# A change to a kernel

A Trainium2 kernel in Tile for eight cores. Each change is traced through the code before it is run; then its result is given, and at the end why.

## The inputs

From the reference program:

~~~python
kernel_name = 'mk_sandwich_d1_jaxref_r8_2fe901'
~~~

The reference program's inputs, by name, type and shape, before any split over the cores:

~~~text
L0_attn_x: bfloat16 [1, 2048, 128]
L0_attn_Wq: bfloat16 [128, 128]
L0_attn_Wk: bfloat16 [128, 128]
L0_attn_Wv: bfloat16 [128, 128]
L0_attn_gq: bfloat16 [8]
L0_attn_gk: bfloat16 [8]
L0_attn_Wo: bfloat16 [128, 128]
L0_attn_bo: bfloat16 [128]
L0_attn_ln_w: bfloat16 [128]
L0_attn_ln_b: bfloat16 [128]
L0_ffn_ln_gamma: bfloat16 [128]
L0_ffn_ln_beta: bfloat16 [128]
L0_ffn_router_w: bfloat16 [128, 8]
L0_ffn_gate_up_w: bfloat16 [8, 128, 1024]
L0_ffn_down_w: bfloat16 [8, 512, 128]
L0_ffn_shared_gate_up_w: bfloat16 [128, 256]
L0_ffn_shared_down_w: bfloat16 [128, 128]
~~~

## The kernel

This version passes the check below. Lines that stand in the diff are not repeated here, as marked.

~~~python
import math
import numpy as np
import concourse.bass as bass
import concourse.tile as tile
from concourse import mybir
F32 = mybir.dt.float32
BF16 = mybir.dt.bfloat16
F16 = mybir.dt.float16
ACT = mybir.ActivationFunctionType
ALU = mybir.AluOpType
AX = mybir.AxisListType
NCORES = 8
D = 128
H = 16
HD = 8
TOK = 256
NT = TOK // 128
THRESH = 0.29514
SHARP = 15.0
EPS = 1e-5
E = 8
F = 512
FC = F // 128
# ... lines 24 to 31 stand in the diff
    nc = tc.nc
    out = outs[0]
    pid = nc.vector.partition_id()
    NG = len(GROUPS)
    eye = np.eye(128, dtype=np.float16)
    hm = np.zeros((128, H, 32), np.float16)
    for p in range(128):
        hm[p, p // HD, :] = 1.0
    rep = np.zeros((128, 128), np.float16)
    for p in range(128):
        rep[p % HD, p] = 1.0
    iot = np.tile(np.arange(E, dtype=np.float16), (128, 1))
# ... lines 44 to 49 stand in the diff
        tc.sbuf_pool(name="sig", bufs=7) as sgp,
        tc.psum_pool(name="ps_s", bufs=3) as ps_s,
        tc.psum_pool(name="ps_m", bufs=1) as ps_m,
        tc.sbuf_pool(name="gath", bufs=1) as gp,
        tc.manual_schedule(engines={mybir.EngineType.PE, mybir.EngineType.Activation, mybir.EngineType.DVE, mybir.EngineType.Pool}),
    ):
        x_sb = cst.tile([128, NT, D], BF16, name="x_sb")
        nc.sync.dma_start(out=x_sb[:], in_=ins["L0_attn_x"][0].rearrange("(n p) d -> p n d", p=128))
        ident = cst.tile([128, 128], F16, name="ident")
        nc.scalar.dma_start(out=ident[:], in_=eye_d[:])
        wall = cst.tile([128, 3, D], BF16, name="wall")
        nc.sync.dma_start(out=wall[:, 1, :], in_=ins["L0_attn_Wk"][:, :])
        nc.scalar.dma_start(out=wall[:, 0, :], in_=ins["L0_attn_Wq"][:, :])
        lnwb = cst.tile([128, 2], BF16, name="lnwb")
        nc.sync.dma_start(out=lnwb[:, 0:1], in_=ins["L0_attn_ln_w"][:].rearrange("(p o) -> p o", o=1))
        nc.sync.dma_start(out=lnwb[:, 1:2], in_=ins["L0_attn_ln_b"][:].rearrange("(p o) -> p o", o=1))
        consts = cst.tile([128, 256 + H * 32 + E], F16, name="consts")
        nc.sync.dma_start(out=consts[:], in_=c16_d[:])
        nc.sync.dma_start(out=wall[:, 2, :], in_=ins["L0_attn_Wv"][:, :])
        rep_t = consts[0:HD, 0:128]
        hmask = consts[:, 128 : 128 + H * 32].rearrange("p (h q) -> p h q", h=H)
        iota = consts[:, 128 + H * 32 : 128 + H * 32 + E]
        cen_t = consts[:, 128 + H * 32 + E :]
        g8 = cst.tile([HD, 2], BF16, name="g8")
        nc.gpsimd.dma_start(out=g8[:, 0:1], in_=ins["L0_attn_gq"][:].rearrange("(p o) -> p o", o=1))
        nc.gpsimd.dma_start(out=g8[:, 1:2], in_=ins["L0_attn_gk"][:].rearrange("(p o) -> p o", o=1))
        mhalf = cst.tile([128, 1], F32, name="mhalf")
        nc.gpsimd.memset(mhalf[:], -0.5)
        ones = cst.tile([128, 512], F16, name="ones")
        nc.vector.memset(ones[:], 1.0)
# ... lines 80 to 86 stand in the diff
        nc.scalar.activation(out=warm[:], in_=ones[:, 0:1], func=ACT.Sqrt)
        idle_ps = ps_m.tile([128, 512], F32, name="idle_ps", tag="acc")
        def keep_warm(k, ps=None):
            for _ in range(k):
                nc.tensor.matmul(idle_ps[:] if ps is None else ps, lhsT=ones[:, 0:128], rhs=ones[:], start=True, stop=True, skip_group_check=True)
        keep_warm(7)
        st = wk.tile([128, NT, 6], F32, name="st")
        mv = cst.tile([128, NT, 2], F32, name="mv")
        xch = wk.tile([128, NT, D], F16, name="xch")
        for n in range(NT):
            nc.vector.bn_stats(out=st[:, n, :], in_=x_sb[:, n, :])
        for n in range(NT):
            nc.vector.bn_aggr(out=mv[:, n, :], in_=st[:, n, :])
        va = wk.tile([128, 2, NT], F32, name="va")
        nc.vector.tensor_scalar(out=va[:, 1, :], in0=mv[:, :, 1], scalar1=1.0 + EPS, scalar2=EPS * EPS, op0=ALU.mult, op1=ALU.add)
        nc.vector.tensor_scalar(out=va[:, 0, :], in0=mv[:, :, 1], scalar1=EPS, scalar2=None, op0=ALU.add)
        sd = wk.tile([128, 2, NT], F32, name="sd")
        nc.scalar.activation(out=sd[:], in_=va[:], func=ACT.Sqrt)
        rs = cst.tile([128, 2, NT], F32, name="rs")
        nc.vector.reciprocal(out=rs[:], in_=sd[:])
        for n in range(NT):
            nc.vector.tensor_scalar(out=xch[:, n, :], in0=x_sb[:, n, :], scalar1=mv[:, n, 0:1], scalar2=rs[:, 1, n : n + 1], op0=ALU.subtract, op1=ALU.mult)
        rv = wk.tile([128, NT], F32, name="rv")
        nc.vector.tensor_tensor(out=rv[:], in0=rs[:, 0, :], in1=sd[:, 1, :], op=ALU.mult)
        xT_ps = ps_s.tile([128, NT, 128], F16, name="xT_ps", tag="s")
        xT = wk.tile([128, NT, 128], F16, name="xT")
        xTs = wk.tile([128, NT, 128], F16, name="xTs")
        for n in range(NT):
            nc.tensor.transpose(xT_ps[:, n, :], xch[:, n, :], ident[:])
        keep_warm(1)
        for n in range(NT):
            nc.vector.tensor_scalar(out=xTs[:, n, :], in0=xT_ps[:, n, :], scalar1=lnwb[:, 0:1], scalar2=lnwb[:, 1:2], op0=ALU.mult, op1=ALU.add)
        nc.scalar.copy(out=xT[:], in_=xT_ps[:])
        qk_ps = ps_s.tile([128, NT, 512], F32, name="qk_ps", tag="s")
        for n in range(NT):
            nc.tensor.matmul(qk_ps[:, n, 0 : 2 * D], lhsT=xTs[:, n, :], rhs=wall[:, 0:2, :], start=True, stop=True)
        vg_ps = ps_s.tile([128, 2, 512], F32, name="vg_ps", tag="s")
        for n in range(NT):
            nc.tensor.matmul(vg_ps[:, 0, n * D : (n + 1) * D], lhsT=xT[:, n, :], rhs=wall[:, 2, :], start=True, stop=True)
        nc.tensor.matmul(vg_ps[:, 0, NT * D : NT * D + 2], lhsT=rep_t, rhs=g8[:], start=True, stop=True)
        gcol = cst.tile([128, 2], F32, name="gcol")
        keep_warm(4)
        qT = cst.tile([128, TOK], F16, name="qT")
        sq = wk.tile([128, NT, 2 * H, HD], F32, name="sq")
        ss = wk.tile([128, NT, 2 * H], F32, name="ss")
        nrm = wk.tile([128, NT, 2 * H], F32, name="nrm")
# ... lines 133 to 141 stand in the diff
                in0=qT[:, n * 128 + p0 : n * 128 + p0 + m].rearrange("p (o a q) -> p o a q", o=1, q=32).to_broadcast([128, h1 - h0, a, 32]),
                in1=hmask[:, h0:h1, :].unsqueeze(2).to_broadcast([128, h1 - h0, a, 32]),
                op=ALU.mult,
            )
        v_sb = wk.tile([128, NT, D], F32, name="v_sb")
        bd = cst.tile([128, 2, H, HD], F16, name="bd")
        def l2_scale(n):
            nc.vector.scalar_tensor_tensor(
                out=qkh[:, n],
                in0=rn[:, n, :].unsqueeze(2).to_broadcast([128, 2 * H, HD]),
                scalar=1e12,
                in1=qk_ps[:, n, 0 : 2 * D].rearrange("p (h d) -> p h d", d=HD),
                op0=ALU.min,
                op1=ALU.mult,
            )
        def l2_transpose(n):
            qkT_ps = ps_m.tile([128, 2, 128], F16, name="qkT_ps", tag="m")
            for t in (0, 1):
                nc.tensor.transpose(qkT_ps[:, t, :], qkh[:, n, t * H : (t + 1) * H, :].rearrange("p h d -> p (h d)"), ident[:])
            return qkT_ps
        def l2_copy(n, qkT_ps):
            nc.vector.tensor_copy(out=qT[:, n * 128 : (n + 1) * 128], in_=qkT_ps[:, 0, :])
            nc.vector.tensor_copy(out=mine[:, n * 128 : (n + 1) * 128], in_=qkT_ps[:, 1, :])
        for n in range(NT):
            nc.scalar.activation(out=sq[:, n].rearrange("p a b -> p (a b)"), in_=qk_ps[:, n, 0 : 2 * D], func=ACT.Square)
            nc.vector.tensor_reduce(out=ss[:, n, :], in_=sq[:, n], axis=AX.X, op=ALU.add)
        nc.scalar.copy(out=gcol[:], in_=vg_ps[:, 0, NT * D : NT * D + 2])
        for n in range(NT):
            nc.scalar.activation(out=nrm[:, n, :], in_=ss[:, n, :], func=ACT.Sqrt)
        nc.scalar.activation(out=dummy[:], in_=nrm[:, NT - 1, 0:1], func=ACT.Sigmoid)
        nc.vector.reciprocal(out=rn[:, 0, :], in_=nrm[:, 0, :])
        l2_scale(0)
        t0_ps = l2_transpose(0)
        keep_warm(2)
        nc.vector.reciprocal(out=rn[:, 1, :], in_=nrm[:, 1, :])
        l2_copy(0, t0_ps)
# ... lines 178 to 183 stand in the diff
            nc.gpsimd.tensor_scalar(out=bd[:, t], in0=hmask[:, :, 0:HD], scalar1=gcol[:, t : t + 1], scalar2=None, op0=ALU.mult)
        flags = {"started": False}
# ... lines 186 to 192 stand in the diff
        def emit_s(u):
            g, cols = u
            ps = ps_s.tile([128, 2, 512], F32, name="s_ps", tag="s")
            q = qmg[g][:].rearrange("p h q -> p (h q)")
            for k, (j, n, c) in enumerate(cols):
                nc.tensor.matmul(ps[:, k, :], lhsT=kv[j][:, n * 128 : (n + 1) * 128], rhs=q[:, c : c + 512], start=True, stop=True)
            sg = sgp.tile([128, 2, 512], F16, name="sg")
            nc.scalar.activation(out=sg[:], in_=ps[:], func=ACT.Sigmoid, bias=-SHARP * THRESH, scale=SHARP)
# ... lines 201 to 214 stand in the diff
                        stop=True,
                        skip_group_check=True,
                    )
                    flags["started"] = True
        EARLY = 3
        sched = []
        for g in range(EARLY):
            sched += [(u, False) for u in unit_list(g, [0])]
        NEARLY = len(sched)
        for g in range(NG):
            us = unit_list(g, range(0 if g >= EARLY else 1, NCORES))
            sched += [(u, i == len(us) - 1) for i, u in enumerate(us)]
        pend = []
        def push_s(i):
            u, last = sched[i]
# ... lines 230 to 245 stand in the diff
                emit_av(pu, psg)
        last_copy = None
        for j in range(1, NCORES):
            t = cst.tile([128, 2 * TOK], F16, name=f"kv{j}")
            last_copy = nc.vector.tensor_copy(out=t[:], in_=every[:, bass.ds((pid + j) % NCORES, 1), :].rearrange("p o f -> p (o f)"))
            kv[j] = t
        def later(d):
            tc.add_manual_dep(d.ins, last_copy.ins.name, mybir.DependencyInfo(mybir.DependencyClass.Sync, mybir.DependencyReason.DATA), reason="after the gather")
        def load(shape, src, name, dt=BF16):
# ... lines 255 to 272 stand in the diff
        later(nc.sync.dma_start(out=gbb[:, 1:2], in_=ins["L0_ffn_ln_beta"][:].rearrange("(p o) -> p o", o=1)))
        rw = load([128, E], ins["L0_ffn_router_w"][:, :], "rw")
        sgu = load([128, 256], ins["L0_ffn_shared_gate_up_w"][:, :], "sgu")
        sdn = load([128, D], ins["L0_ffn_shared_down_w"][:, :], "sdn")
        guw = cst.tile([128, E, 2 * F], BF16, name="guw")
        dnw = cst.tile([128, E, FC, D], BF16, name="dnw")
# ... lines 279 to 366 stand in the diff
            r1 = wk.tile([128, 1], F32, name="r1", tag="r1")
            nc.gpsimd.tensor_tensor(out=r1[P], in0=s[P, 0:1], in1=mhalf[P], op=ALU.pow)
            yield
            yield
            yield
            v2 = wk.tile([128, 2], F32, name="v2", tag="v2")
            nc.vector.scalar_tensor_tensor(out=v2[P, 0:1], in0=r1[P], scalar=-EPS * (1.0 + EPS), in1=s[P, 1:2], op0=ALU.mult, op1=ALU.add)
            nc.vector.scalar_tensor_tensor(out=v2[P, 1:2], in0=v2[P, 0:1], scalar=r1[P], in1=var1[P, n : n + 1], op0=ALU.mult, op1=ALU.add)
            r2 = wk.tile([128, 1], F32, name="r2", tag="r2")
            nc.gpsimd.tensor_tensor(out=r2[P], in0=v2[P, 1:2], in1=mhalf[P], op=ALU.pow)
            x1c = wk.tile([128, D], F32, name="x1c", tag=f"x1c{g}", bufs=1)
            nc.vector.scalar_tensor_tensor(out=x1c[P], in0=a[P, 0:D], scalar=r1[P], in1=xc[P, n, :], op0=ALU.mult, op1=ALU.add)
            yield
            yield
            yield
            xb = wk.tile([128, D], F16, name="xb", tag="xb")
            nc.vector.tensor_scalar(out=xb[P], in0=x1c[P], scalar1=r2[P], scalar2=None, op0=ALU.mult)
            yield
            bT_ps = ps_m.tile([128, 128], F16, name="bT_ps", tag="m")
            nc.tensor.transpose(bT_ps[:, :m], xb[P], ident[P, p0 : p0 + m])
            warm_up(2)
            bT = wk.tile([128, 128], F16, name="bT", tag=f"bT{g}", bufs=1)
            nc.vector.tensor_scalar(out=bT[:, :m], in0=bT_ps[:, :m], scalar1=gbb[:, 0:1], scalar2=gbb[:, 1:2], op0=ALU.mult, op1=ALU.add)
            yield
            yield
            combT = wk.tile([128, E, 128], F16, name="bTc", tag=f"bTc{g}", bufs=1)
            def gate_mm(gu, es):
                nf = FC if es[0] < E else 1
                for k, e in enumerate(es):
                    for f in range(nf):
                        lw = guw[:, e, f * 128 : (f + 1) * 128] if e < E else sgu[:, 0:128]
                        o = (k * nf + f) * m
                        nc.tensor.matmul(gu[:, 0, o : o + m], lhsT=lw, rhs=bT[:, :m], start=True, stop=True)
            def up_mm(gu, es):
                nf = FC if es[0] < E else 1
                for k, e in enumerate(es):
                    for f in range(nf):
                        lw = guw[:, e, F + f * 128 : F + (f + 1) * 128] if e < E else sgu[:, 128:256]
                        o = (k * nf + f) * m
                        nc.tensor.matmul(gu[:, 1, o : o + m], lhsT=lw, rhs=combT[:, e, :m] if e < E else bT[:, :m], start=True, stop=True)
            def sigma(gu, w):
# ... lines 408 to 415 stand in the diff
            def h_part(gu, b, w):
                h = wk.tile([128, 512], BF16, name="h", tag=f"h{g}", bufs=5)
                nc.vector.scalar_tensor_tensor(out=h[:, :w], in0=b[:, :w], scalar=10.0 * SIG10, in1=gu[:, 1, :w], op0=ALU.min, op1=ALU.mult)
                return h
            def router():
                l_ps = ps_m.tile([128, E], F32, name="l_ps", tag="m")
                nc.tensor.matmul(l_ps[P], lhsT=bT[:, :m], rhs=rw[:], start=True, stop=True)
                mx = wk.tile([128, 8], F32, name="mx", tag="mx")
                nc.vector.max(out=mx[P], in_=l_ps[P])
                ix = wk.tile([128, 8], mybir.dt.uint32, name="ix", tag="ix")
                nc.vector.max_index(out=ix[P], in_max=mx[P], in_values=l_ps[P])
                ixf = wk.tile([128, 2], F32, name="ixf", tag="ixf")
                nc.vector.tensor_copy(out=ixf[P], in_=ix[P, 0:2])
                return mx, ixf
            def router_weights(mx, ixf):
                w2 = wk.tile([128, 2], F32, name="w2", tag="w2")
                nc.scalar.activation(out=w2[P, 0:1], in_=mx[P, 1:2], func=ACT.Sigmoid, bias=mx[P, 0:1], scale=-1.0)
                nc.scalar.activation(out=w2[P, 1:2], in_=mx[P, 0:1], func=ACT.Sigmoid, bias=mx[P, 1:2], scale=-1.0)
                cm = wk.tile([128, 2, E], F32, name="cm", tag="cm")
                for i in range(2):
                    nc.vector.tensor_scalar(out=cm[P, i], in0=iota[P], scalar1=ixf[P, i : i + 1], scalar2=w2[P, i : i + 1], op0=ALU.is_equal, op1=ALU.mult)
                comb = wk.tile([128, E], F16, name="comb", tag="comb")
                nc.vector.tensor_tensor(out=comb[P], in0=cm[P, 0], in1=cm[P, 1], op=ALU.add)
                return comb
            def spread(comb):
                cb = ps_m.tile([128, 512], F32, name="cb", tag="m")
                for e in range(E):
                    nc.tensor.matmul(
                        cb[:, e * m : (e + 1) * m], lhsT=comb[P, e : e + 1].to_broadcast([m, 128]), rhs=ident[P, p0 : p0 + m], start=True, stop=True
                    )
                nc.vector.tensor_tensor(
                    out=combT[:, :, :m],
                    in0=cb[:, : E * m].rearrange("p (e q) -> p e q", e=E),
                    in1=bT[:, :m].rearrange("p (o q) -> p o q", o=1).to_broadcast([128, E, m]),
                    op=ALU.mult,
# ... lines 451 to 470 stand in the diff
                sgm = sigma(gu, width(batches[0]))
# ... lines 472 to 533 stand in the diff
            nc.tensor.matmul(f_ps[P], lhsT=yT[:, :m], rhs=cen_t, start=True, stop=True)
            f = wk.tile([128, D + 1], F32, name="f", tag=f"f{g}", bufs=1)
            nc.gpsimd.memset(f[P, D:], math.sqrt(EPS * D))
            nc.vector.tensor_copy(out=f[P, 0:D], in_=f_ps[P])
            s3 = wk.tile([128, 1], F32, name="s3", tag="s3")
            junk2 = wk.tile([128, D + 1], F32, name="junk2", tag="junk2")
            nc.vector.scalar_tensor_tensor(out=junk2[P], in0=f[P], scalar=1.0 / D, in1=f[P], op0=ALU.mult, op1=ALU.mult, accum_out=s3[P])
            r3 = wk.tile([128, 1], F32, name="r3", tag="r3")
            nc.gpsimd.tensor_tensor(out=r3[P], in0=s3[P], in1=mhalf[P], op=ALU.pow)
            xr = wk.tile([128, D], F32, name="xr", tag=f"xr{g}", bufs=1)
            nc.vector.tensor_scalar(out=xr[P], in0=x1c[P], scalar1=mv[P, n, 0:1], scalar2=None, op0=ALU.add)
            yield
            yield
            yield
            nc.vector.scalar_tensor_tensor(out=fin[P, n, :], in0=f[P, 0:D], scalar=r3[P], in1=xr[P], op0=ALU.mult, op1=ALU.add)
            yield
            ev = evs[g]
            k = cc.remote_dma_broadcast_einops(ev[:], fin[P, n, :], remote_sem=cc.sems[1 + g], repeat="R p f -> S p R f")
            cc.wait_inc(cc.sems[1 + g], k, acquire=[ev[:]])
            nc.sync.dma_start(out=out[0].rearrange("(r t) d -> t r d", r=NCORES)[n * 128 + p0 : n * 128 + p0 + m], in_=ev[:])
        running = [setup()]
        def step():
            for r in list(running):
                if next(r, "end") == "end":
                    running.remove(r)
        def pop_av():
            pu, psg, pl = pend.pop(0)
            emit_av(pu, psg)
            if pl:
                r = rest(pu[0], pu[0] == NG - 1)
                next(r)
                running.append(r)
        hold = 0
        for i in range(NEARLY, len(sched)):
            push_s(i)
            step()
            if hold:
                hold -= 1
            elif len(pend) > 2:
                pop_av()
                if sched[i - len(pend)][1]:
                    hold = 2
                elif len(pend) > 2:
                    pop_av()
            step()
        while pend:
            pop_av()
        while running:
            step()
        ccm.__exit__(None, None, None)
~~~

## The check

Each version is built for the chip and then run in the instruction-level simulator with its race detector on. The run must end, and the outputs must be finite and agree with the reference within bounds. A version can fail by a data race, a semaphore race, a deadlock, NaN or inf, wrong values, a read of memory that it has not written, or a refusal by the build. The simulator fills memory that was never written with NaN and refuses most reads of bytes that still belong to an earlier tile. Tile gives a tile its slot at its first write; tiles of one tag take their slots in the order in which the code first writes them, while other ready work may be reordered; a deadlock over slots is found when the kernel is built. The race detector takes semaphore waits and drains, with what follows from them, as order. Queue order serves between TensorE's matmuls and transposes, except in the row-tile case below; on another engine it does not order a compute instruction's write after an earlier compute instruction's read, whatever the distance. It also counts as data races, when nothing orders them, two engines on one PSUM bank and 32-partition quadrant, reads included; two matmuls from different row tiles of one tiling mode into one bank and quadrant; and two Pool instructions in which different Q7 cores both read or both write the same 16 partitions, the cores being counted from each operand's start partition. A wait on an engine's compute instruction covers its earlier compute instructions. Most reads of SBUF or PSUM bytes last written under another tensor's name are refused, padding included.

## Change 1, to the kernel above

~~~diff
--- before.py
+++ after.py
@@ -24,8 +24,9 @@
 SIG10 = 1.0 / (1.0 + math.exp(-10.0))
 SIGM10 = 1.0 / (1.0 + math.exp(10.0))
 ALL = [list(range(NCORES))]
-GROUPS = [(0, 0, 64), (0, 64, 64), (1, 0, 64), (1, 64, 32), (1, 96, 32)]
-SLOTS = 4
+GROUPS = [(0, 0), (0, 64), (1, 0), (1, 64)]
+M = 64
+HPM = 128 // M
 def input_shard_spec():
     return {"L0_attn_x": (None, ("core_a", "core_b", "hbm"), None)}
 def kernel(tc, ins, outs):
@@ -44,6 +45,11 @@
     cen = (np.eye(128) - 1.0 / 128.0).astype(np.float16)
     eye_d = nc.inline_tensor(eye, name="eye_table")
     c16_d = nc.inline_tensor(np.concatenate([rep, hm.reshape(128, -1), iot, cen], axis=1), name="c16_table")
+    pos = np.zeros((128, HPM), np.float32)
+    for p in range(128):
+        pos[p, (p // HD) % HPM] = 1.0
+    c32 = np.concatenate([pos, np.full((128, 1), math.sqrt(EPS * D)), np.ones((128, 64))], axis=1).astype(np.float32)
+    c32_d = nc.inline_tensor(c32, name="c32_table")
     with (
         tc.sbuf_pool(name="const", bufs=1) as cst,
         tc.sbuf_pool(name="work", bufs=2) as wk,
@@ -80,7 +86,7 @@
         mine = gp.tile([128, 2 * TOK], F16, name="mine")
         every = gp.tile([128, NCORES, 2 * TOK], F16, name="every")
         fin = gp.tile([128, NT, D], BF16, name="fin")
-        evs = [gp.tile([m, NCORES, D], BF16, name=f"ev{g}") for g, (n, p0, m) in enumerate(GROUPS)]
+        evs = [gp.tile([M, NCORES, D], BF16, name=f"ev{g}") for g, (n, p0) in enumerate(GROUPS)]
         ccm = tc.collective(replica_groups=ALL, shared_outs=[every[:]] + [e[:] for e in evs], sems=1 + NG)
         cc = ccm.__enter__()
         warm = wk.tile([128, 1], F32, name="warm")
@@ -133,9 +139,10 @@
         rn = wk.tile([128, NT, 2 * H], F32, name="rn")
         qkh = wk.tile([128, NT, 2 * H, HD], F16, name="qkh")
         dummy = wk.tile([128, 1], F32, name="dummy")
-        qmg = [cst.tile([128, H, m], F16, name=f"qm{g}") for g, (n, p0, m) in enumerate(GROUPS)]
+        qmg = [cst.tile([128, H, M], F16, name=f"qm{g}") for g, (n, p0) in enumerate(GROUPS)]
         def make_qm(g, h0, h1):
-            n, p0, m = GROUPS[g]
+            n, p0 = GROUPS[g]
+            m = M
             a = m // 32
             nc.vector.tensor_tensor(
                 out=qmg[g][:, h0:h1, :].rearrange("p h (a q) -> p h a q", q=32),
@@ -178,6 +185,7 @@
         make_qm(0, 0, 8)
         make_qm(0, 8, 16)
         l2_scale(1)
+        make_qm(1, 0, 8)
         for n in range(NT):
             nc.scalar.activation(out=v_sb[:, n, :], in_=vg_ps[:, 0, n * D : (n + 1) * D], func=ACT.Copy, scale=rv[:, n : n + 1])
         for t in (1, 0):
@@ -186,7 +194,7 @@
         accs = {}
         kv = [mine] + [None] * (NCORES - 1)
         def unit_list(g, js):
-            m = GROUPS[g][2]
+            m = M
             kts = [(j, n) for j in js for n in range(NT)]
             cols = [(j, n, c) for j, n in kts for c in range(0, H * m, 512)]
             return [(g, cols[i : i + 2]) for i in range(0, len(cols), 2)]
@@ -201,14 +209,14 @@
             return sg
         def emit_av(u, sg):
             g, cols = u
-            m = GROUPS[g][2]
+            m = M
             w = HD * (128 // m)
             acc = accs["acc"]
             for k, (j, n, c) in enumerate(cols):
                 for b in range(4):
                     i = c // 128 + b
                     nc.tensor.matmul(
-                        acc[:, g % SLOTS, i * w : (i + 1) * w],
+                        acc[:, g, i * w : (i + 1) * w],
                         lhsT=sg[:, k, b * 128 : (b + 1) * 128],
                         rhs=kv[j][:, TOK + n * 128 + i * w : TOK + n * 128 + (i + 1) * w],
                         start=not flags["started"],
@@ -230,16 +238,17 @@
             pend.append((u, emit_s(u), last))
         push_s(0)
         t1_ps = l2_transpose(1)
+        push_s(1)
         l2_copy(1, t1_ps)
+        make_qm(1, 8, 16)
         for n in range(NT):
             nc.tensor.matmul(vg_ps[:, 1, n * D : (n + 1) * D], lhsT=mine[:, n * 128 : (n + 1) * 128], rhs=bd[:, 1].rearrange("p h d -> p (h d)"), start=True, stop=True)
         nc.vector.tensor_tensor(out=mine[:, TOK:], in0=vg_ps[:, 1, 0 : NT * D], in1=v_sb[:].rearrange("p n d -> p (n d)"), op=ALU.mult)
         inc = cc.remote_dma_broadcast_einops(every[:], mine[:], remote_sem=cc.sems[0], repeat="R p f -> S p R f")
         cc.wait_inc(cc.sems[0], inc, acquire=[every[:]])
-        accs["acc"] = ps_m.tile([128, SLOTS, D], F32, name="acc", tag="acc")
-        make_qm(1, 0, H)
+        accs["acc"] = ps_m.tile([128, NG, D], F32, name="acc", tag="acc")
         make_qm(2, 0, H)
-        for i in range(1, NEARLY):
+        for i in range(2, NEARLY):
             push_s(i)
             if len(pend) > 2:
                 pu, psg, pl = pend.pop(0)
@@ -255,18 +264,8 @@
             t = cst.tile(shape, dt, name=name)
             later(nc.sync.dma_start(out=t[:], in_=src))
             return t
-        hpms = sorted({128 // m for _, _, m in GROUPS})
-        wor = {}
-        for hpm in hpms:
-            wt = cst.tile([128 // hpm, hpm, D], BF16, name=f"wor{hpm}")
-            for i in range(H // hpm):
-                later(
-                    nc.sync.dma_start(
-                        out=wt[i * HD : (i + 1) * HD, :, :],
-                        in_=ins["L0_attn_Wo"][i * hpm * HD : (i + 1) * hpm * HD, :].rearrange("(hh d) o -> d hh o", hh=hpm),
-                    )
-                )
-            wor[hpm] = wt
+        wo = load([128, D], ins["L0_attn_Wo"][:, :], "wo")
+        c32_t = load([128, HPM + 65], c32_d[:], "c32", F32)
         bob = load([128, D], ins["L0_attn_bo"][:].partition_broadcast(128), "bob")
         gbb = cst.tile([128, 2], BF16, name="gbb")
         later(nc.sync.dma_start(out=gbb[:, 0:1], in_=ins["L0_ffn_ln_gamma"][:].rearrange("(p o) -> p o", o=1)))
@@ -279,88 +278,76 @@
         for e in range(E):
             later(nc.sync.dma_start(out=guw[:, e, :], in_=ins["L0_ffn_gate_up_w"][e]))
             later(nc.sync.dma_start(out=dnw[:, e, :, :], in_=ins["L0_ffn_down_w"][e].rearrange("(c p) d -> p c d", p=128)))
-        wog, bdp, gTg = {}, {}, []
+        gMg = []
         xc = cst.tile([128, NT, D], F32, name="xc")
         var1 = cst.tile([128, NT], F32, name="var1")
-        boch = cst.tile([1, D], F16, name="boch")
-        boc = cst.tile([128, D], F32, name="boc")
+        boc = cst.tile([128, D + 1], F32, name="boc")
+        woc = cst.tile([128, D], F16, name="woc")
         def setup():
             yield
             for n in range(NT):
                 nc.vector.tensor_scalar(out=xc[:, n, :], in0=x_sb[:, n, :], scalar1=mv[:, n, 0:1], scalar2=None, op0=ALU.subtract)
-            for hpm in hpms:
-                bdp[hpm] = cst.tile([128, hpm, H // hpm, HD], F16, name=f"bdp{hpm}")
-                nc.vector.tensor_copy(out=bdp[hpm][:], in_=bd[:, 0].rearrange("p (i hh) d -> p hh i d", hh=hpm))
-            yield
             nc.vector.tensor_scalar(out=var1[:], in0=mv[:, :, 1], scalar1=1.0 + EPS, scalar2=1.0 + EPS + EPS * EPS, op0=ALU.mult, op1=ALU.add)
-            for g, (n, p0, m) in enumerate(GROUPS):
-                yield
-                yield
-                hpm = 128 // m
+            for _ in range(6):
+                yield
+            wom = wk.tile([128, 2], F32, name="wom")
+            nc.vector.tensor_reduce(out=wom[:, 0:1], in_=wo[:], axis=AX.X, op=ALU.add)
+            nc.vector.tensor_reduce(out=wom[:, 1:2], in_=bob[:], axis=AX.X, op=ALU.add)
+            nc.vector.tensor_scalar(out=wom[:], in0=wom[:], scalar1=1.0 / D, scalar2=None, op0=ALU.mult)
+            nc.vector.tensor_scalar(out=woc[:], in0=wo[:], scalar1=wom[:, 0:1], scalar2=None, op0=ALU.subtract)
+            nc.vector.tensor_scalar(out=boc[:, 0:D], in0=bob[:], scalar1=wom[:, 1:2], scalar2=None, op0=ALU.subtract)
+            nc.vector.tensor_copy(out=boc[:, D:], in_=c32_t[:, HPM : HPM + 1])
+            for g, (n, p0) in enumerate(GROUPS):
                 if g >= EARLY:
                     make_qm(g, 0, H)
-                gt_ps = ps_m.tile([128, 128], F32, name="gt_ps", tag="m")
-                gT = cst.tile([m, hpm, m], F32, name=f"gT{g}")
-                for hh in range(hpm):
-                    nc.tensor.matmul(
-                        gt_ps[:m, hh * m : (hh + 1) * m],
-                        lhsT=bdp[hpm][:, hh].rearrange("p i d -> p (i d)"),
-                        rhs=qT[:, n * 128 + p0 : n * 128 + p0 + m],
-                        start=True,
-                        stop=True,
-                    )
-                nc.vector.tensor_copy(out=gT[:].rearrange("p a b -> p (a b)"), in_=gt_ps[:m, :])
-                gTg.append(gT)
-            for _ in range(8):
-                yield
-            for hpm in hpms:
-                p = 128 // hpm
-                wom = wk.tile([128, hpm], F32, name="wom", tag=f"wom{hpm}")
-                nc.vector.tensor_reduce(out=wom[:p], in_=wor[hpm][:], axis=AX.X, op=ALU.add)
-                nc.vector.tensor_scalar(out=wom[:p], in0=wom[:p], scalar1=1.0 / D, scalar2=None, op0=ALU.mult)
-                wt = cst.tile([p, hpm, D], F16, name=f"wog{hpm}")
-                nc.vector.tensor_tensor(out=wt[:], in0=wor[hpm][:], in1=wom[:p].unsqueeze(2).to_broadcast([p, hpm, D]), op=ALU.subtract)
-                wog[hpm] = wt
-            bom = wk.tile([128, 1], F32, name="bom")
-            nc.vector.tensor_reduce(out=bom[:], in_=bob[:], axis=AX.X, op=ALU.add)
-            nc.vector.tensor_scalar(out=bom[:], in0=bom[:], scalar1=1.0 / D, scalar2=None, op0=ALU.mult)
-            nc.vector.tensor_scalar(out=boc[:], in0=bob[:], scalar1=bom[:], scalar2=None, op0=ALU.subtract)
-            nc.vector.tensor_copy(out=boch[:], in_=boc[0:1, :])
+                yield
+                yield
+                gt_ps = ps_m.tile([128, M], F32, name="gt_ps", tag="m")
+                nc.tensor.matmul(gt_ps[:], lhsT=bd[:, 0].rearrange("p h d -> p (h d)"), rhs=qT[:, n * 128 + p0 : n * 128 + p0 + M], start=True, stop=True)
+                gM = cst.tile([128, HPM, M], F32, name=f"gM{g}")
+                for hh in range(HPM):
+                    nc.vector.tensor_scalar(out=gM[:, hh, :], in0=gt_ps[:], scalar1=c32_t[:, hh : hh + 1], scalar2=None, op0=ALU.mult)
+                gMg.append(gM)
         def rest(g, tail):
-            n, p0, m = GROUPS[g]
-            hpm = 128 // m
+            n, p0 = GROUPS[g]
+            m = M
             P = slice(p0, p0 + m)
             acc = accs["acc"]
-            cg = wk.tile([128, m], F16, name="cg", tag="cg")
-            for hh in range(hpm):
-                nc.vector.tensor_copy(
-                    out=cg[hh * m : (hh + 1) * m, :].rearrange("p (i d) -> p i d", d=HD),
-                    in_=acc[hh * m : (hh + 1) * m, g % SLOTS, :].rearrange("p (i hh d) -> p hh i d", hh=hpm, d=HD)[:, hh],
-                )
-            if g + SLOTS < NG:
-                nc.vector.memset(acc[:, g % SLOTS, :], 0.0)
+            cg = wk.tile([128, D], F16, name="cg", tag="cg")
+            nc.vector.tensor_copy(out=cg[:], in_=acc[:, g, :])
+            nc.vector.memset(acc[:, g, 0:m], 0.0)
+            yield
             yield
             yield
             def warm_up(k):
                 if tail:
-                    keep_warm(k, acc[:].rearrange("p a b -> p (a b)"))
+                    gw = ps_s.tile([128, 512], F32, name="idle2_ps", tag="s")
+                    keep_warm(k, gw[:])
             cT_ps = ps_m.tile([128, 128], F16, name="cT_ps", tag="m")
-            nc.tensor.transpose(cT_ps[:m, :], cg[:], ident[:])
-            cT = wk.tile([128, hpm, m], F16, name="cT", tag="cT")
-            nc.vector.tensor_tensor(out=cT[:m], in0=cT_ps[:m, :].rearrange("p (a b) -> p a b", a=hpm), in1=gTg[g][:], op=ALU.mult)
+            nc.tensor.transpose(cT_ps[:], cg[:], ident[:])
+            cT = wk.tile([128, HPM, m], F16, name="cT", tag="cT")
+            nc.vector.tensor_tensor(out=cT[:], in0=cT_ps[:].rearrange("p (a b) -> p a b", a=HPM), in1=gMg[g][:], op=ALU.mult)
             warm_up(2)
             yield
             yield
-            a_ps = ps_m.tile([128, D], F32, name="a_ps", tag="m")
-            for hh in range(hpm):
-                nc.tensor.matmul(a_ps[P, :], lhsT=cT[:m, hh, :], rhs=wog[hpm][:, hh, :], start=hh == 0, stop=hh == hpm - 1)
+            a_ps = ps_m.tile([128, D + 1], F32, name="a_ps", tag="m")
+            if tail:
+                nc.tensor.matmul(a_ps[P, :], lhsT=c32_t[0:1, HPM + 1 : HPM + 1 + m], rhs=boc[0:1, :], start=True, stop=False)
+            for hh in range(HPM):
+                nc.tensor.matmul(a_ps[P, 0:D], lhsT=cT[:, hh, :], rhs=woc[:], start=hh == 0 and not tail, stop=hh == HPM - 1)
             warm_up(6)
-            a = wk.tile([128, D + 1], F32, name="a", tag=f"a{g}", bufs=1)
-            nc.gpsimd.memset(a[P, D:], math.sqrt(EPS * D))
-            nc.vector.tensor_tensor(out=a[P, 0:D], in0=a_ps[P, :], in1=boc[P], op=ALU.add)
+            if tail:
+                a = a_ps
+            else:
+                a = wk.tile([128, D + 1], F32, name="a", tag=f"a{g}", bufs=1)
+                nc.gpsimd.memset(a[P, D:], math.sqrt(EPS * D))
+                nc.vector.tensor_tensor(out=a[P, 0:D], in0=a_ps[P, 0:D], in1=boc[P, 0:D], op=ALU.add)
             s = wk.tile([128, 2], F32, name="s12", tag=f"s12{g}", bufs=1)
             junk = wk.tile([128, 2, D + 1], F32, name="junk", tag="junk")
-            nc.vector.scalar_tensor_tensor(out=junk[P, 0], in0=a[P], scalar=1.0 / D, in1=a[P], op0=ALU.mult, op1=ALU.mult, accum_out=s[P, 0:1])
+            if tail:
+                nc.scalar.activation(out=junk[P, 0], in_=a[P], func=ACT.Square, scale=1.0 / math.sqrt(D), accum_out=s[P, 0:1])
+            else:
+                nc.vector.scalar_tensor_tensor(out=junk[P, 0], in0=a[P], scalar=1.0 / D, in1=a[P], op0=ALU.mult, op1=ALU.mult, accum_out=s[P, 0:1])
             nc.vector.scalar_tensor_tensor(
                 out=junk[P, 1, 0:D], in0=a[P, 0:D], scalar=2.0 * (1.0 + EPS) / D, in1=xc[P, n, :], op0=ALU.mult, op1=ALU.mult, accum_out=s[P, 1:2]
             )
@@ -408,8 +395,8 @@
                 sgm = wk.tile([128, 512], F16, name="sgm", tag=f"sgm{g}", bufs=3)
                 nc.scalar.activation(out=sgm[:, :w], in_=gu[:, 0, :w], func=ACT.Sigmoid)
                 return sgm
-            def b_part(gu, sgm, w):
-                nc.vector.tensor_scalar(out=sgm[:, :w], in0=sgm[:, :w], scalar1=SIGM10, scalar2=None, op0=ALU.max)
+            def b_part(gu, sgm, w, eng=None):
+                (eng or nc.vector).tensor_scalar(out=sgm[:, :w], in0=sgm[:, :w], scalar1=SIGM10, scalar2=None, op0=ALU.max)
                 b = wk.tile([128, 512], F16, name="b", tag="b", bufs=4)
                 nc.vector.scalar_tensor_tensor(out=b[:, :w], in0=gu[:, 0, :w], scalar=-10.0, in1=sgm[:, :w], op0=ALU.max, op1=ALU.mult)
                 return b
@@ -451,20 +438,26 @@
                 )
             be = 128 // m
             batches = [[E]] + [list(range(i, i + be)) for i in range(0, E, be)]
-            hs = []
-            def y_mms():
-                for es, h in hs:
-                    nf = FC if es[0] < E else 1
-                    for k, e in enumerate(es):
-                        for f in range(nf):
-                            o = (k * nf + f) * m
-                            yield h[:, o : o + m], dnw[:, e, f, :] if e < E else sdn[:]
+            yT_ps = acc[:, g, 0:m]
+            def y_mm(es, h, last=False):
+                nf = FC if es[0] < E else 1
+                for k, e in enumerate(es):
+                    for f in range(nf):
+                        o = (k * nf + f) * m
+                        nc.tensor.matmul(
+                            yT_ps,
+                            lhsT=dnw[:, e, f, :] if e < E else sdn[:],
+                            rhs=h[:, o : o + m],
+                            start=False,
+                            stop=True,
+                            skip_group_check=True,
+                        )
             def width(es):
                 return len(es) * (FC if es[0] < E else 1) * m
             def new_gu():
                 return ps_s.tile([128, 2, 512], F32, name="gu_ps", tag="s")
-            rt = router()
             if not tail:
+                rt = router()
                 gu = new_gu()
                 gate_mm(gu, batches[0])
                 up_mm(gu, batches[0])
@@ -472,62 +465,66 @@
                 yield
                 yield
                 comb = router_weights(*rt)
-                hs.append((batches[0], h_part(gu, b_part(gu, sgm, width(batches[0])), width(batches[0]))))
+                todo = (batches[0], gu, sgm)
                 yield
                 yield
                 yield
                 spread(comb)
                 yield
                 yield
-                prev = None
+                ready = None
                 for es in batches[1:]:
                     gu = new_gu()
                     gate_mm(gu, es)
+                    sgm = sigma(gu, width(es))
+                    te, tg, ts = todo
+                    done = (te, h_part(tg, b_part(tg, ts, width(te)), width(te)))
+                    todo = (es, gu, sgm)
+                    yield
                     up_mm(gu, es)
-                    sgm = sigma(gu, width(es))
-                    if prev is not None:
-                        pe_, pg, ps_ = prev
-                        hs.append((pe_, h_part(pg, b_part(pg, ps_, width(pe_)), width(pe_))))
-                    prev = (es, gu, sgm)
+                    yield
+                    if ready is not None:
+                        y_mm(*ready)
+                    ready = done
                     yield
                     yield
-                pe_, pg, ps_ = prev
-                hs.append((pe_, h_part(pg, b_part(pg, ps_, width(pe_)), width(pe_))))
-                yield
-                yield
-                yield
-                yT_ps = ps_m.tile([128, 128], F32, name="yT_ps", tag="m")
-                mms = list(y_mms())
-                for i, (h, wd) in enumerate(mms):
-                    nc.tensor.matmul(yT_ps[:, :m], lhsT=wd, rhs=h, start=i == 0, stop=i == len(mms) - 1)
+                te, tg, ts = todo
+                done = (te, h_part(tg, b_part(tg, ts, width(te)), width(te)))
+                yield
+                y_mm(*ready)
+                yield
+                yield
+                yield
+                y_mm(*done)
             else:
-                gus = []
-                for es in batches[:3]:
-                    gu = new_gu()
-                    gate_mm(gu, es)
-                    gus.append(gu)
-                up_mm(gus[0], batches[0])
+                rt = router()
+                gus, sgs = [], []
+                for i in range(3):
+                    gus.append(new_gu())
+                    gate_mm(gus[i], batches[i])
+                    if i == 0:
+                        up_mm(gus[0], batches[0])
+                sgs.append(sigma(gus[0], width(batches[0])))
                 comb = router_weights(*rt)
-                sgs = [sigma(gus[i], width(batches[i])) for i in range(3)]
+                sgs += [sigma(gus[i], width(batches[i])) for i in (1, 2)]
+                bs = [b_part(gus[0], sgs[0], width(batches[0]))]
+                h = h_part(gus[0], bs[0], width(batches[0]))
                 spread(comb)
-                bs = [b_part(gus[i], sgs[i], width(batches[i])) for i in range(2)]
-                for i, es in enumerate(batches):
-                    if 1 <= i < 3:
-                        up_mm(gus[i], es)
-                    elif i >= 3:
+                bs.append(b_part(gus[1], sgs[1], width(batches[1])))
+                y_mm(batches[0], h)
+                for i in range(1, len(batches)):
+                    es = batches[i]
+                    up_mm(gus[i], es)
+                    if i + 2 < len(batches):
                         gus.append(new_gu())
-                        gate_mm(gus[i], es)
-                        up_mm(gus[i], es)
-                        sgs.append(sigma(gus[i], width(es)))
-                    if len(bs) <= i:
-                        bs.append(b_part(gus[i], sgs[i], width(es)))
-                    hs.append((es, h_part(gus[i], bs[i], width(es))))
-                yT_ps = ps_m.tile([128, 128], F32, name="yT_ps", tag="m")
-                mms = list(y_mms())
-                for i, (h, wd) in enumerate(mms):
-                    nc.tensor.matmul(yT_ps[:, :m], lhsT=wd, rhs=h, start=i == 0, stop=i == len(mms) - 1)
+                        gate_mm(gus[i + 2], batches[i + 2])
+                        sgs.append(sigma(gus[i + 2], width(batches[i + 2])))
+                    if i + 1 < len(batches):
+                        bs.append(b_part(gus[i + 1], sgs[i + 1], width(batches[i + 1]), nc.gpsimd))
+                    h = h_part(gus[i], bs[i], width(es))
+                    y_mm(es, h)
             yT = wk.tile([128, 128], F16, name="yT", tag="yT")
-            nc.vector.tensor_copy(out=yT[:, :m], in_=yT_ps[:, :m])
+            nc.vector.tensor_copy(out=yT[:, :m], in_=yT_ps)
             yield
             yield
             f_ps = ps_m.tile([128, D], F32, name="f_ps", tag="m")
~~~

### Trace

1. The diff, in order.
   - `GROUPS` becomes four groups of 64 queries: (0,0), (0,64), (1,0), (1,64). `M` = 64, `HPM` = 2, and `SLOTS` goes.
   - A table `c32` of 2 + 1 + 64 fp32 columns is added.
   - `evs`, `qmg` and `make_qm` use `M`.
   - `make_qm(1, 0, 8)` moves up behind `l2_scale(1)`. `push_s(1)` moves between `l2_transpose(1)` and `l2_copy(1, t1_ps)`, and the early loop starts at 2.
   - `acc` is [128, 4, 128] F32, tag "acc".
   - `wor`/`wog`/`gTg` are replaced by `wo`, `woc` and `gMg`.
   - In `rest`, the head selection moves into the mask `gM`. The tail keeps `a` in PSUM, tag "m", and warms the PE in a tag "s" tile.
   - The y sums go into `acc[:, g, 0:m]`, and the batch loops are reordered. One `b_part` uses Pool.

2. PSUM space. `ps_s` has 3 slots of 2*512*4 = 4096 bytes, two banks each, so 6 banks. Tags "acc" and "m" take one bank each. `acc` is 4*128*4 = 2048 bytes, exactly one bank, and `a_ps` is 129*4 = 516 bytes. The total is 8 banks, which fits.

3. Mask algebra. `emit_av` has w = 8*2 = 16 and i from 0 to 7, so all 128 columns of a group are written. An `acc` row is hh*64+q and a column is i*16+hh'*8+d. After the transpose, `gM[:, hh, :]` multiplies by `pos[p, hh]`, which is 1 where (p//8)%2 == hh. That keeps hh' == hh, and `woc` rows are h*8+d in the same order. The algebra closes.

4. Do the y sums add onto zero? `y_mm` uses `start=False` on columns that `emit_av` wrote on all 128 partitions. The Trainium skill's PSUM page says VectorE writes leave the `has_written` bits alone and that a matmul without `first_mm` adds where a bit is set. The bits are set, and `nc.vector.memset(acc[:, g, 0:m], 0.0)` supplies the zero after `cg` is copied. The only start in this bank is the very first AV matmul, through `flags["started"]`, and the tail's warm matmuls no longer touch `acc`. This closes.

5. Can tag "m" with one slot lock up, since the tail's `a_ps` lives until `x1c`? The units are 6 early, then 14, 14, 14 and 16, so group 2 ends at index 47 and is popped at i = 49. It is resumed once in that iteration and 28 times in i = 50..63, so 29 times before `while running`.
   The tail writes `a_ps` at its resume 5 and reads it in `x1c` at resume 8. Group 2 is then at resumes 34 to 37. Its `spread` came at 19 and its `f_ps` comes at 43, with no "m" tile between them. No cycle is found.

6. Tag "s" with three slots. A non-tail rest holds gate tiles from resume 14 to 37, while rests start about 28 steps apart, so two non-tail rests do not hold together. In the tail the third gate tile may wait for the first. The first is freed by `h_part(gus[0], ...)`, whose inputs are `up_mm(gus[0], ...)`, issued before the third gate, and `sgs[0]`, issued before `sigma` of gates 1 and 2. No cycle is found here either.

7. The early score units. `unit_list(0, [0])` gives `kts` = (0,0), (0,1). With H*m = 1024, `range(0, 1024, 512)` gives c = 0 and 512. The columns are (0,0,0), (0,0,512), (0,1,0), (0,1,512). Taken in pairs, `sched[0]` has n = 0 twice and `sched[1]` has n = 1 twice.
   - `push_s(0)` reads `kv[0][:, 0:128]`, which is `mine[:, 0:128]`. `l2_copy(0, t0_ps)` wrote it earlier.
   - `push_s(1)` reads `lhsT=kv[j][:, n * 128 : (n + 1) * 128]` with j = 0 and n = 1, so `mine[:, 128:256]`.

   Who wrote those bytes? The K writer is `nc.vector.tensor_copy(out=mine[:, n * 128 : (n + 1) * 128], in_=qkT_ps[:, 1, :])`, called with n = 1 only by `l2_copy(1, t1_ps)`. The changed order is `t1_ps = l2_transpose(1)`, `push_s(1)`, `l2_copy(1, t1_ps)`, so the read is traced before the write.

8. Could something else have filled or ordered them? `mine` is a fresh tile of pool "gath" with one buffer. Its other writers are `l2_copy(0, ...)`, columns 0 to 127, and the later V product into `mine[:, TOK:]`, columns 256 and up. No memset touches it. The regions left out of the first listing around `mine` and around the early pushes stand in the diff and hold no further writer.
   Dependencies follow the traced order, so the matmul gets no read-after-write edge to the later copy; the copy instead waits for the matmul's read. PE therefore loads a stationary operand from 128 columns that nothing has written, on every schedule. The `rhs`, `qmg[0]`, is ready, so the matmul does run.

9. The consequence. Those bytes are NaN fill, so two full score banks of unit 1 and its `sg` would be spoiled and pass on into `acc`. The first event is the read itself, in the early phase before the gather. `push_s(2)` and later units follow `l2_copy(1)` and are sound.

10. The other moved line, `make_qm(1, 0, 8)`, needs `qT[:, 64:128]`, which `l2_copy(0, t0_ps)` wrote before it. `make_qm(2, 0, H)` reads columns 128 to 191 after `l2_copy(1)`. Both close.

11. The tail's bias matmul. `c32_t[0:1, 3:67]` is 64 ones and `boc[0:1, :]` is 129 wide with the constant in column 128, both fp32. The fp16 matmuls then add to columns 0 to 127. Column 128 gets no later matmul with `stop`; by the PSUM page `last_mm` has no observable effect on the chip, and how the group check sees it is not shown. The vector operations on `a` take a single PSUM tensor, and Pool's `b_part` touches only `sgm` in SBUF.

12. Weighing. The certain fault, and the earliest, is `push_s(1)` before `l2_copy(1, t1_ps)`: K columns 128 to 255 of `mine` are read before any write. The same event could be reported as NaN, but its nature is a read of never-written memory. The group check in step 11 is only a possibility. The forecast is failure by a read of unwritten memory.

Verdict before the run: it reads memory that it has not written, or goes out of bounds (chance of passing: 4 in 100).

### Result

The version read memory that it had not written, or went out of bounds.

~~~text
concourse.bass_interp.WorkerFailure: Worker process crashed during simulation: 1 (exit code 1), 2 (exit code 1), 3 (exit code 1), 4 (exit code 1), 5 (exit code 1), 6 (exit code 1), 7 (exit code 1), 8 (exit code 1)
Worker 1 raised RuntimeError: Attempt to read data for sbuf tensor mine_136 (id: 14) accessed memory that's uninitialized
(The other workers' errors are in this exception's `raised`, and on stderr.)
~~~

## Trying a fix

Steps 7 and 8 found this fault: the message names the sbuf tensor `mine_136` as uninitialized, and `push_s(1)` reads `mine[:, 128:256]` before `l2_copy(1, t1_ps)` writes it. A repair needs that write traced first; moving the push one line down keeps it ahead of the V work.

~~~diff
--- before.py
+++ after.py
@@ -239,6 +239,6 @@
         push_s(0)
         t1_ps = l2_transpose(1)
+        l2_copy(1, t1_ps)
         push_s(1)
-        l2_copy(1, t1_ps)
         make_qm(1, 8, 16)
         for n in range(NT):
~~~

Both copies of `l2_copy(1, t1_ps)` now precede the score matmuls of unit 1, so Tile makes them wait for K. The second `s_ps` takes the slot of `qk_ps`, last read by the earlier `l2_scale(1)`, so no slot cycle arises and PSUM stays at 8 banks. The reordered rests were never reached in the failed run; the tail's fp32 bias matmul, whose column 128 gets no later matmul, is the main remaining risk, though a smaller one than success. Chance of passing: 77 in 100.

The patched version passed the check.

The run confirms that tracing K's write before `push_s(1)` cures the fault, and with it that the slots and the tail's bias matmul are accepted; the patched version was not run on a chip. The unit still stands ahead of the V work, so the change's purpose is kept.

## Why change 1 failed

The rule that decides the case is the check's: a matmul's read of memory the version has not written is refused. Tile makes a read wait only for a write traced earlier. Before the change, `push_s(1)` came from the early loop, behind `l2_copy(1, t1_ps)`.

A chip could give wrong values: group 0's scores for the second half of the core's own keys would be formed from whatever SBUF held, and they enter `acc`.

The trace in hindsight. Steps 7 and 8 decided it, and both hold.

Step 5 holds on a recount that leaves out the first `next(r)`: the tail writes `a_ps` at resume 5 and three yields lead to resume 8, where `r1` serves `v2` and `x1c`. The schedule has 6 + 14 + 14 + 14 + 16 = 64 units, and 50..63 is 14 trips with two steps, so 28 holds too.

Step 4 is false in "The only start in this bank": `idle_ps` has the tag "acc" in the same pool with one buffer, so the earlier `keep_warm` matmuls, with `start=True`, write that bank too. All of them are traced before `acc` is first written, so the step's conclusion stands.

Step 11 left the group check open; the patched version keeps that matmul and passes, so the check accepts it. The pass also bears out that there is no cycle over slots, as steps 5 and 6 found.

Step 6 is false in "the third gate tile may wait for the first": tag "s" has three slots, so the tile that takes the slot of `gus[0]` is the fourth, from `gus.append(new_gu())` at i = 1. `h_part(gus[0], ...)` is traced ahead of it, so the step's conclusion stands.

To carry over. When a score unit is moved earlier to overlap work, expand its index list and confirm that every column it reads, here the second key half, is written by a line traced before it.
